# Differential attention between two top-2 mixture-of-experts passes with layer normalisation

A Trainium2 kernel in raw Bass, and a series of changes to it. Each change is traced through the code, then its result is given.

The kernel runs one program per engine and orders all of them with semaphores; the `Steps` helper adds a wait after an instruction whose result the same engine needs next. Tokens are routed to experts, scattered as rows to DRAM by Pool, processed in `SLOTS` tiles per pass by PE, ACT and DVE, and merged back, once before the attention over four batches and once after it. Every layer normalisation has an index `n`: DVE writes mean and variance to `mv[n % LN]` and counts `ln_stats`, Pool computes scale and bias in `rstd(n)` and counts `ln_rstd`, and ACT or DVE applies them. At the end SP loads the expert results into `zs[b]`, ACT weighs the first result in `weigh`, DVE adds the target and the second result, and the normalised sum is added to `x`. The last two batches run this tail in halves, and SP stores each finished piece once `x_done` has reached its count.

## The inputs

The reference program's inputs, by name, type and shape:

~~~text
L0_attn_x: float32 [4, 1024, 128]
L0_attn_w_q12: float32 [128, 256]
L0_attn_w_k12: float32 [128, 256]
L0_attn_w_v: float32 [128, 128]
L0_attn_lambda_q1: float32 [128]
L0_attn_lambda_k1: float32 [128]
L0_attn_lambda_q2: float32 [128]
L0_attn_lambda_k2: float32 [128]
L0_ffn_Wr: float32 [8, 128]
L0_ffn_br: float32 [8]
L0_ffn_W1: float32 [8, 512, 128]
L0_ffn_b1: float32 [8, 512]
L0_ffn_W2: float32 [8, 128, 512]
L0_ffn_b2: float32 [8, 128]
L0_ffn_gamma: float32 [128]
L0_ffn_beta: float32 [128]
~~~

## The kernel

This version passes the check below. Parts that the changes do not touch are left out, as marked.

~~~python
import concourse.bass as bass
from concourse import mybir
import itertools
from contextlib import ExitStack
F32 = mybir.dt.float32
F32R = mybir.dt.float32r
I32 = mybir.dt.int32
ALU = mybir.AluOpType
ACT = mybir.ActivationFunctionType
AX_X = mybir.AxisListType.X
PE, DVE, ACTE = mybir.EngineType.PE, mybir.EngineType.DVE, mybir.EngineType.Activation
P = 128
class Steps:
    def __init__(self, eng, sem):
        self.eng, self.sem, self.n = eng, sem, 0
    def then(self, ins):
        ins.then_inc(self.sem, 1)
        self.n += 1
        self.eng.wait_ge(self.sem, self.n)
def macaron_kernel(nc, x_in, w_q12, w_k12, w_v, lq1, lk1, lq2, lk2, Wr, br, W1, b1, W2, b2, gamma, beta, out):
    BATCHES, S, D = x_in.shape
    E, F, _ = W1.shape
    TB = S // P
    NT = BATCHES * TB
    N = BATCHES * S
    FC = F // P
    PAIRS = 2 * TB
    GB = BATCHES // 2
    GN = GB * S
    REGION = GN + P
    ROW = D + 1
    GSLOTS = 2 * GN // P + E - 1
    SLOTS = 2 * GSLOTS
    RING = 16
    EPS = 1e-5
    SCALE = float(D) ** -0.25
    LAMBDA_INIT = 0.8
    OUT_GAIN = (1.0 - LAMBDA_INIT) ** -2
    QG = 4
    assert D == P and S == TB * P and F % P == 0 and SLOTS % 2 == 0 and FC % 2 == 0 and TB % QG == 0
    rows = [nc.dram_tensor(f"rows{g}", [E * REGION + P, ROW], F32).ap() for g in range(2)]
    yrows = [nc.dram_tensor(f"yrows{g}", [GSLOTS * P, D], F32).ap() for g in range(2)]
    results = nc.dram_tensor("results", [2 * N, D], F32).ap()
    ctx = ExitStack()
    with ctx:
        def sb(name, cols, dt=F32, parts=P):
            return ctx.enter_context(nc.sbuf_tensor(name, [parts, cols], dt))
        def sem(name):
            return ctx.enter_context(nc.semaphore(name))
        banks = ctx.enter_context(nc.psum_tensor("banks", [P, 8 * 512], F32))
        def bank(i, a=0, b=512):
            return banks[:, i * 512 + a:i * 512 + b]
# ... lines 53 to 55 left out
        BLOCK = B2_AT + D
# ... lines 57 to 68 left out
        LN = 4
# ... lines 70 to 72 left out
        G = E * TB
# ... lines 74 to 81 left out
        GT = GN // P
# ... lines 83 to 100 left out
        def lent(n):
            at[0] += n
            return scratch[:, at[0] - n:at[0]]
# ... lines 104 to 109 left out
        def lent_z(n):
            zat[0] += n
            return zb[0:1, zat[0] - n:zat[0]]
# ... lines 113 to 116 left out
        eidf, offf, roff = lent_z(GSLOTS), lent_z(GSLOTS), lent_z(GSLOTS)
        zs = [zb, xmh[:, :].bitcast(F32), xml[:, :].bitcast(F32), scratch[:, 0:PAIRS * D]]
        sums = [sum_r, xn[0], xn[1], scratch[:, 5 * S + (2 * TB * QG - TB) * P:]]
        nb = sb("nb", 2 * TB)
        l1, l2 = sb("l1", TB), sb("l2", TB)
# ... lines 122 to 124 left out
        (router_loaded, router_ready, w_loaded, small_loaded, masks_made, pool_step, dve_step, wT_ps, w1_sb, w2_sb, wr_ps,
         lam_in, lam_ps, lam_exp, ln_stats, ln_rstd, rows_ready, rows_copied, tgtT_ps, tgtT_sb, logits_ps, lg_read,
         gap_ready, gap_exp, cnt_ready, prefix_ps, slots_ready, table_ready, pads_sent,
         xT_ps, xT_sb, hT_ps, hT_sb, y_ps, y_sb,
         z_used, xn_ready, xnT_ps, xnTh_sb, xnTl_sb, qkT_ps, qkT_sb, M_ps, M_sb, xm_ps, xmh_sb, xml_sb,
         s_ps, nb_ready, p_ready, diff_ready, dT_ps, dT_sb, oT_ps, oT_sb, o_ps, values_added, beta_added,
         ss_ready, so_ready, weighted, scaled, x_done, stored) = (sem(n) for n in (
            "router_loaded", "router_ready", "w_loaded", "small_loaded", "masks_made", "pool_step", "dve_step", "wT_ps",
            "w1_sb", "w2_sb", "wr_ps", "lam_in", "lam_ps", "lam_exp", "ln_stats", "ln_rstd", "rows_ready",
            "rows_copied", "tgtT_ps", "tgtT_sb", "logits_ps", "lg_read", "gap_ready", "gap_exp", "cnt_ready",
            "prefix_ps", "slots_ready", "table_ready", "pads_sent", "xT_ps", "xT_sb",
            "hT_ps", "hT_sb", "y_ps", "y_sb", "z_used", "xn_ready",
            "xnT_ps", "xnTh_sb", "xnTl_sb", "qkT_ps", "qkT_sb", "M_ps", "M_sb", "xm_ps", "xmh_sb", "xml_sb",
            "s_ps", "nb_ready", "p_ready", "diff_ready", "dT_ps", "dT_sb", "oT_ps", "oT_sb", "o_ps",
            "values_added", "beta_added", "ss_ready", "so_ready", "weighted", "scaled", "x_done", "stored"))
        zs_loaded = [sem(f"zs_loaded{b}") for b in range(BATCHES)]
        zs_rest = [sem(f"zs_rest{b}") for b in range(GB, BATCHES)]
        counts_ready = sem("counts_ready")
        found_rows = sem("found_rows")
        hT_first, w1_first, w1_rest = sem("hT_first"), sem("w1_first"), sem("w1_rest")
        x_loaded = [sem(f"x_loaded{b}") for b in range(BATCHES)]
        xt_loaded = [sem(f"xt_loaded{r}") for r in range(RING)]
        rows_sent = [sem(f"rows_sent{par}") for par in range(2)]
        went_by = sem("went_by")
        z_loaded = [sem(f"z_loaded{h}") for h in range(2)]
        y_sent = [sem(f"y_sent{r}") for r in range(RING)]
        y_written = [sem(f"y_written{r}") for r in range(RING)]
        x_v = x_in.rearrange("b (p j) d -> b p (j d)", p=P)
        out_v = out.rearrange("b (p j) d -> b p (j d)", p=P)
        results_v = results.rearrange("(b p j) d -> b p (j d)", p=P, b=BATCHES)
        row_places = [t.rearrange("p (j k r) -> p j k r", j=TB, k=2)
                      for t in (rowbuf[:, 0:TB * 2 * ROW], rowbuf[:, TB * 2 * ROW:], more_rows[:, 0:TB * 2 * ROW], more_rows[:, TB * 2 * ROW:])]
        def rows_bank(a):
            return 6 if a < BATCHES else 7
        def xT_of(T):
            return xT[:, T % 2 * P:(T % 2 + 1) * P]
        def staged(T, c, n=1):
            return w1s[:, T % 2 * F + c * P:T % 2 * F + (c + n) * P]
        def hT_at(T, c):
            return bank(2 + 2 * (T % 2) + 2 * c // FC, c % (FC // 2) * P, (c % (FC // 2) + 1) * P)
        def hT_of(T, c):
            return hT[:, (T % 2 * FC + c) * P:(T % 2 * FC + c + 1) * P]
        def y_at(T):
            return bank((6, 1)[T % 2], 0, D)
        def values_bank(b, g):
            return 7 if (b, g) == (BATCHES - 1, GROUPS - 1) else 6
        def rows_of(p, b):
            return row_places[b % 2 if p else b]
        mv = [mvs[:, i * 2 * TB:(i + 1) * 2 * TB].rearrange("p (j c) -> p j c", c=2) for i in range(LN)]
        rs, nm = ([t[:, i * TB:(i + 1) * TB] for i in range(LN)] for t in (rss, nms))
        blocks_v = blocks[:, :].rearrange("p (e c) -> p e c", e=E)
        dest_v = dest[:, :].rearrange("p (t k) -> p t k", k=2)
# ... lines 177 to 179 left out
        def by_expert(t):
            return t[:, :].rearrange("p (e t) -> p e t", e=E)
        def by_tile(t):
            return t[:, :].rearrange("p (e t) -> p t e", e=E)
        def over_experts(t):
            return t[:, :].unsqueeze(2).broadcast_to([P, TB, E])
        def over_tiles(t):
            return t[:, :].unsqueeze(2).broadcast_to([P, E, TB])
# ... lines 188 to 192 left out
        def sent(T, r):
            return 16 * -(-(T - r) // RING)
        def y_gone(T):
            r = T % RING
            return (y_written[r], sent(T, r)) if T - RING < SLOTS else (y_sent[r], sent(T, r) - sent(SLOTS, r))
        N_SMALL = 10
        GROUPS = TB // QG
        Y_BEHIND = 12
        BETA_AT = 18
        FIND_AT = (8, GSLOTS + 1)
        GATHER_AT = GSLOTS + 1
        MERGE_AT = GATHER_AT + 9
        MERGING = dict(zip(range(6), [1] * 6)) | {9: 2, 10: 2, 11: 2, 12: 1, 13: 2, 14: 2, 16: 1, 17: 1, 18: 1, 19: 1, 20: 2, 21: 2, 22: 1}
        STATS_AT, TURN_AT = 2, 10
        CHOOSE_AT = TURN_AT + 4
        ROWS_AT = 19
        LAST_AT, LAST_BY = GSLOTS + 9, 9
        def halves_of(tiles):
            return range(tiles * TB // 2, (tiles + 1) * TB // 2)
        def choose_tile(b):
            return 0 if b == BATCHES - 1 else 2
        def wait_apart(eng, *waits):
            for sem, v in waits:
                eng.wait_ge(sem, v)
            eng.sem_inc(went_by, 1)
        block = ctx.enter_context(nc.Block())
        @block.sync
        def _(sp):
# ... lines 221 to 227 left out
            for i, l in enumerate((lq1, lk1, lq2, lk2)):
                sp.dma_start(lamv[:, i:i + 1], l.rearrange("(d a) -> d a", a=1)).then_inc(small_loaded, 16)
            sp.dma_start(gammab[:, :], gamma.partition_broadcast(P)).then_inc(small_loaded, 16)
            sp.dma_start(betab[:, :], beta.partition_broadcast(P)).then_inc(small_loaded, 16)
            sp.dma_start(blocks_v[:, :, B2_AT:BLOCK], b2.partition_broadcast(P)).then_inc(small_loaded, 16)
# ... lines 233 to 235 left out
            def pad(g, e):
                at = sp.value_load(carry_i[0:1, g * E + e:g * E + e + 1], min_val=0, max_val=E * REGION)
                sp.dma_start(rows[g][bass.ds(at, P), :], padrows[:, :]).then_inc(pads_sent, 16)
# ... lines 239 to 256 left out
            def all_sent(g):
                for r in range(RING):
                    sp.wait_ge(y_sent[r], sent(SLOTS + GSLOTS * (g + 1), r) - sent(SLOTS, r))
# ... lines 260 to 280 left out
            for s in range(SLOTS):
# ... lines 282 to 285 left out
                if s == GSLOTS:
                    group_ready(1, 1)
                load(1, s)
                if s == GSLOTS + RING - 1:
                    all_sent(0)
                    for b in range(GB):
                        sp.dma_start(zs[b][:, :], results_v[b]).then_inc(zs_loaded[b], 16)
            all_sent(1)
            for b in range(GB, BATCHES):
                for h in range(2):
                    c = slice(h * TB * D, (h + 1) * TB * D)
                    sp.dma_start(zs[b][:, c], results_v[b][:, c]).then_inc((zs_loaded[b], zs_rest[b - GB])[h], 16)
            for b in range(GB):
                sp.wait_ge(x_done, b + 1)
                sp.dma_start(out_v[b], x[:, b * TB * D:(b + 1) * TB * D]).then_inc(stored, 16)
            for i in range(2 * GB):
                sp.wait_ge(x_done, GB + i + 1)
                c = slice(i % 2 * TB * D // 2, (i % 2 + 1) * TB * D // 2)
                sp.dma_start(out_v[GB + i // 2][:, c], x[:, (GB + i // 2) * TB * D:][:, c]).then_inc(stored, 16)
            sp.wait_ge(stored, 16 * 3 * GB)
        @block.gpsimd
        def _(pool):
            steps = Steps(pool, pool_step)
            pool.memset(ident[:, :], 0.0)
            pool.memset(upper[:, :], 1.0)
            pool.memset(ones[:, :], 1.0)
            pool.memset(nhalf[:, :], -0.5)
            pool.memset(onesE[:, :], 1.0)
            pool.memset(padrows[:, :], 0.0)
# ... lines 315 to 319 left out
            steps.then(pool.iota(sidx[:, :], [[1, GSLOTS]], base=0, channel_multiplier=0, allow_small_or_imprecise_dtypes=True))
            pool.affine_select(out=ident[:, :], in_=ident[:, :], compare_op=ALU.not_equal, fill=1.0, base=0,
                               pattern=[[-1, P]], channel_multiplier=1)
            pool.affine_select(out=upper[:, :], in_=upper[:, :], compare_op=ALU.is_gt, fill=0.0, base=0,
                               pattern=[[1, P]], channel_multiplier=-1)
            pool.iota(padrows[:, D:ROW].bitcast(I32), [[0, 1]], base=2 * N, channel_multiplier=1)
            steps.then(pool.affine_select(out=by_expert(segm), in_=by_expert(segm), compare_op=ALU.not_equal, fill=0.0, base=0,
                                          pattern=[[0, E], [1, TB]], channel_multiplier=0))
            pool.nop().then_inc(masks_made, 1)
            def rstd(n, tiles=range(TB)):
                c = slice(tiles[0], tiles[-1] + 1)
                rs_n, nm_n = rs[n % LN][:, c], nm[n % LN][:, c]
                wait_apart(pool, (ln_stats, n + 1))
                steps.then(pool.tensor_scalar(rs_n, mv[n % LN][:, c, 1], EPS, 0.0, ALU.add, ALU.add))
                steps.then(pool.tensor_tensor(rs_n, rs_n, nhalf[:, c], ALU.pow))
                steps.then(pool.tensor_tensor(nm_n, mv[n % LN][:, c, 0], rs_n, ALU.mult))
                pool.tensor_scalar(nm_n, nm_n, -1.0, 0.0, ALU.mult, ALU.add).then_inc(ln_rstd, 1)
            def scatter(p, b, pieces=range(2 * TB)):
                if pieces[0] == 0:
                    wait_apart(pool, (slots_ready, BATCHES * p + b + 1), (rows_copied, BATCHES * p + b + 1))
                for i in pieces:
                    j, k = i // 2, i % 2
                    pool.indirect_dma_start(rows[b // GB], bass.IndirectOffsetOnAxis(slot_v[:, b, j, k:k + 1], 0),
                                            rows_of(p, b)[:, j, k, :], None).then_inc(rows_sent[b % 2], 16)
            def gather(b, pieces):
                for i in pieces:
# ... lines 346 to 352 left out
            def all_written(g):
                for r in range(RING):
                    wait_apart(pool, (y_written[r], sent(GSLOTS * (g + 1), r)))
            def send(s):
                T = SLOTS + s
# ... lines 358 to 362 left out
            def value_scale(b, g):
                pool.wait_ge(ss_ready, GROUPS * b + g + 1)
                part = slice(g * QG, (g + 1) * QG)
                steps.then(pool.tensor_scalar(so[:, part], ss[:, part], OUT_GAIN / D, OUT_GAIN * EPS, ALU.mult, ALU.add))
                steps.then(pool.tensor_tensor(so[:, part], so[:, part], nhalf[:, 0:QG], ALU.pow))
                pool.tensor_tensor(so[:, part], so[:, part], r1[:, part], ALU.mult).then_inc(so_ready, 1)
            for b in range(BATCHES):
                rstd(b)
            for b in range(GB):
                scatter(0, b)
            for s in range(SLOTS):
# ... lines 374 to 381 left out
                if s in (MERGE_AT + 12, MERGE_AT + 22):
                    rstd(BATCHES + (s - MERGE_AT - 12) // 10)
            all_written(1)
            n = BATCHES + 2
            for b in range(BATCHES):
# ... lines 387 to 389 left out
                if after:
                    rstd(n)
                    n += 1
                if last:
                    value_scale(b - 1, 1)
                    rstd(n)
                    n += 1
                if after:
                    if b < 2:
                        gather(b + 2, range(4))
                    rstd(n)
                    n += 1
                if b < 2:
# ... lines 403 to 411 left out
            scatter(1, BATCHES - 2, range(6, 12))
            rstd(n)
            scatter(1, BATCHES - 2, range(12, PAIRS))
            for s in range(SLOTS):
                send(s)
                if ROWS_AT <= s < ROWS_AT + TB:
                    i = 2 * (s - ROWS_AT)
                    scatter(1, BATCHES - 1, range(i, i + 2))
                if s in (LAST_AT + 15, LAST_AT + LAST_BY + 15):
                    rstd(4 * BATCHES + (s - LAST_AT - 15) // LAST_BY)
            for i in range(2 * GB):
                rstd(4 * BATCHES + GB + i, halves_of(i % 2))
        @block.scalar
        def _(act):
            act.dma_start(wr[:, :], Wr).then_inc(router_loaded, 16)
            act.dma_start(b1r, b1.rearrange("e (c f) -> (e c) f", f=P)).then_inc(router_loaded, 16)
            act.dma_start(brb[:, :], br.partition_broadcast(P)).then_inc(router_loaded, 16)
            def weights(experts):
                for g in experts:
                    act.wait_ge(wT_ps, 2 * g + 1)
                    act.activation(blocks_v[:, g, 0:F], bank(g % 2), ACT.Copy).then_inc(w1_sb, 1)
            def normalise(dst, src, n, tiles=range(TB)):
                act.wait_ge(ln_rstd, n + 1)
                for j in tiles:
                    ins = act.activation(dst(j), src[:, j * D:(j + 1) * D], ACT.Identity, scale=rs[n % LN][:, j:j + 1], bias=nm[n % LN][:, j:j + 1])
                return ins
            def make_rows(p, b, n, tiles=range(TB)):
                if p:
                    act.wait_ge(rows_sent[b % 2], 16 * PAIRS * (BATCHES // 2 + b // 2))
                ins = normalise(lambda j: rows_of(p, b)[:, j, 0, 0:D], x[:, b * TB * D:(b + 1) * TB * D], n, tiles)
                if tiles[-1] == TB - 1:
                    ins.then_inc(rows_ready, 1)
            def make_xn(b, n, tiles=range(TB)):
                ins = normalise(lambda j: xn[b % 2][:, j * D:(j + 1) * D], x[:, b * TB * D:(b + 1) * TB * D], n, tiles)
                if tiles[-1] == TB - 1:
                    ins.then_inc(xn_ready, 1)
            def copy_rows(p, b):
                act.wait_ge(rows_ready, BATCHES * p + b + 1)
                rb = rows_of(p, b)[:, :, 0, 0:D]
                act.activation(rows_of(p, b)[:, :, 1, 0:D], rb, ACT.Copy)
                act.activation(tgt[:, b * TB * D:(b + 1) * TB * D].rearrange("p (j d) -> p j d", j=TB), rb, ACT.Copy).then_inc(rows_copied, 1)
            def copy_tgtT(a, i):
                act.wait_ge(tgtT_ps, 2 * a + i + 1)
                act.activation(tgtT[:, i * 512:(i + 1) * 512], bank(rows_bank(a)), ACT.Copy).then_inc(tgtT_sb, 1)
# ... lines 456 to 475 left out
            def step(p, s):
                t = SLOTS * p + s
                if s + 2 < SLOTS:
                    e_at[s + 2] = expert_offset(ACTE, s + 2)
                    copy_xT(t + 2)
                    stage_first(t + 2, e_at[s + 2])
                if 0 <= s + 1 < SLOTS:
                    relu_first(t + 1, e_at.pop(s + 1))
# ... lines 484 to 506 left out
            def attention(b, n):
# ... lines 508 to 520 left out
                for i in range(TB):
# ... lines 522 to 528 left out
                    if i == TB - 1:
# ... lines 530 to 536 left out
                        if after:
                            make_xn(b + 1, n + after + last, halves_of(1))
                    probabilities(i, 0)
                    if after and i == TB - 1:
# ... lines 541 to 552 left out
                    if after and i in (2, 3):
                        ins = normalise(lambda j: sum_r[:, j * D:(j + 1) * D], sum_r, n, halves_of(i - 2))
                        if i == 3:
                            ins.then_inc(scaled, 1)
                    if last and after and i in (4, 5):
                        make_rows(1, b - 1, n + after, halves_of(i - 4))
                    if last and not after and i == 4:
                        make_rows(1, b - 1, n)
                    if after and i == 6:
                        make_xn(b + 1, n + after + last, halves_of(0))
                if after:
                    copy_xm(b + 1)
                    squares(b, 0)
                else:
                    o_copy(b, 0)
                    gap(a)
                    squares(b, 0)
                    copy_rows(1, b - 1)
                if last and after:
                    copy_tgtT(a, 1)
                dT_copy(b, TB - 2)
                return n + 2 * after + last
            def weigh(f, tiles):
                act.wait_ge(zs_loaded[f], 16)
                if f >= GB and tiles[0]:
                    act.wait_ge(zs_rest[f - GB], 16)
                for j in tiles:
                    c = (f * TB + j) * 2
                    ins = act.activation(sums[f][:, j * D:(j + 1) * D], zs[f][:, 2 * j * D:(2 * j + 1) * D], ACT.Copy, scale=wts[:, c:c + 1])
                if tiles[-1] == TB - 1 or f >= GB:
                    ins.then_inc(weighted, 1)
            def rescale(f, tiles):
                n = 4 * BATCHES + (f if f < GB else 2 * f - GB + tiles[0] * 2 // TB)
                ins = normalise(lambda j: sums[f][:, j * D:(j + 1) * D], sums[f], n, tiles)
                if tiles[-1] == TB - 1 or f >= GB:
                    ins.then_inc(scaled, 1)
            def turned_rows(p, b, n):
                make_rows(p, b, n)
                for i in range(2):
                    copy_tgtT(BATCHES * p + b, i)
                copy_rows(p, b)
            act.wait_ge(masks_made, 1)
            act.activation(ss[:, :], nhalf[:, :], ACT.Identity)
            act.wait_ge(wr_ps, 1)
            for b in range(BATCHES):
# ... lines 598 to 618 left out
            for s in range(-2, SLOTS):
# ... lines 620 to 633 left out
                if s == GSLOTS - 1:
                    act.wait_ge(table_ready, 4)
                for f in range(GB):
                    weight = s - LAST_AT - 4 * f
                    if 0 <= weight < 4:
                        weigh(f, range(2 * weight, 2 * weight + 2))
                    scale = s - LAST_AT - 18 - LAST_BY * f
                    if 0 <= scale < 2:
                        rescale(f, range(4 * scale, 4 * scale + 4))
            weigh(2, halves_of(0))
            weigh(2, halves_of(1))
            weigh(3, halves_of(0))
            rescale(2, halves_of(0))
            weigh(3, halves_of(1))
            rescale(2, halves_of(1))
            rescale(3, halves_of(0))
        @block.tensor
        def _(pe):
            def three(o, ah, al, bh, bl):
                pe.matmul(o, ah, bh, start=True, stop=False)
                pe.matmul(o, ah, bl, start=False, stop=False)
                return pe.matmul(o, al, bh, start=False, stop=True)
            def router_weights():
                pe.wait_ge(masks_made, 1)
                pe.wait_ge(router_loaded, 48)
# ... lines 659 to 721 left out
            def step(p, s):
                t = SLOTS * p + s
                if s + 2 < SLOTS:
                    turn_x(t + 2)
                    w_at[s + 2] = expert_offset(PE, s + 2)
                if 0 <= s + 1 < SLOTS:
                    first(t + 1)
                if s >= 0:
                    second(t, w_at.pop(s))
# ... lines 731 to 878 left out
        def _(dve):
# ... lines 880 to 896 left out
            def minus_lambda():
                dve.wait_ge(lam_exp, 1)
                steps.then(dve.tensor_tensor(nlam[:, :], lame[:, 1:2], lame[:, 0:1], ALU.subtract))
                steps.then(dve.tensor_scalar(nlam[:, :], nlam[:, :], -LAMBDA_INIT, None, ALU.add))
            def linked(ins):
                ins.then_inc(dve_step, 1)
                steps.n += 1
                wait_apart(dve, (dve_step, steps.n))
            def tile_stats(st, src, tiles=range(TB)):
                for j in tiles:
                    ins = dve.bn_stats(st[:, j * 6:(j + 1) * 6], src(j))
                return ins
            def batch_stats(st, n):
                for j in range(TB):
                    ins = dve.bn_aggr(mv[n % LN][:, j, :], st[:, j * 6:(j + 1) * 6])
                ins.then_inc(ln_stats, 1)
            def x_tile(b):
                return lambda j: x[:, (b * TB + j) * D:(b * TB + j + 1) * D]
            def sum_tile(j):
                return sum_r[:, j * D:(j + 1) * D]
            def x_stats(b, n):
                if n:
                    dve.wait_ge(ln_stats, n)
                linked(tile_stats(st_x, x_tile(b)))
                batch_stats(st_x, n)
# ... lines 922 to 924 left out
            def choose(a):
                dve.wait_ge(lg_read, a + 1)
                for m, oh in ((m1, oh1), (m2, oh2)):
                    steps.then(dve.tensor_reduce(m[:, :], by_tile(lg), AX_X, ALU.max))
                    steps.then(dve.tensor_tensor(by_tile(eq), by_tile(lg), over_experts(m), ALU.is_equal))
                    yield
                    steps.then(dve.tensor_tensor(eq[:, :], eq[:, :], first[:, :], ALU.mult))
                    steps.then(dve.tensor_reduce(kk[:, :], by_tile(eq), AX_X, ALU.max))
                    yield
                    steps.then(dve.tensor_tensor(by_tile(oh), by_tile(eq), over_experts(kk), ALU.is_equal))
                    if oh is oh1:
                        steps.then(dve.scalar_tensor_tensor(lg[:, :], oh1[:, :], -3.0e38, lg[:, :], ALU.mult, ALU.add))
                        yield
                dve.tensor_tensor(cnt[:, :], oh1[:, :], oh2[:, :], ALU.add).then_inc(cnt_ready, 1)
                dve.tensor_tensor(ex[:, :], m2[:, :], m1[:, :], ALU.subtract).then_inc(gap_ready, 1)
                yield
            def place(a, b):
                par, p = b % 2, a // BATCHES
                if p:
                    dve.wait_ge(rows_sent[par], 16 * PAIRS * (a // 2))
                dve.tensor_copy(rows_of(p, b)[:, :, :, D].bitcast(I32), dest_v[:, b * TB:(b + 1) * TB, :])
                dve.wait_ge(gap_exp, a + 1)
                steps.then(dve.tensor_scalar(den[:, :], ex[:, :], 1.0, None, ALU.add))
                w = wts[:, b * 2 * TB:(b + 1) * 2 * TB].rearrange("p (t k) -> p t k", k=2)
                steps.then(dve.reciprocal(den[:, :], den[:, :]))
                dve.tensor_copy(w[:, :, 0], den[:, :])
                dve.tensor_tensor(w[:, :, 1], ex[:, :], den[:, :], ALU.mult)
                yield
                dve.wait_ge(prefix_ps, a + 1)
                totals = bank(7, G, 2 * G)
                steps.then(dve.tensor_tensor_scan(run[:, :], segm[:, :], totals, 0.0, ALU.mult, ALU.add))
                steps.then(dve.tensor_tensor(pos[:, :], run[:, :], totals, ALU.subtract))
                yield
                steps.then(dve.tensor_tensor(pos[:, :], pos[:, :], bank(7, 0, G), ALU.add))
                steps.then(dve.tensor_tensor(by_expert(pos), by_expert(pos), over_tiles(carry), ALU.add))
                yield
                steps.then(dve.tensor_tensor(carry[:, :], carry[:, :], by_expert(run)[:, :, TB - 1], ALU.add))
                sf = slotf[:, b * PAIRS:(b + 1) * PAIRS]
                sv = sf.rearrange("p (t k) -> p t k", k=2)
                for k, oh in enumerate((oh1, oh2)):
                    steps.then(dve.tensor_tensor(eq[:, :], oh[:, :], pos[:, :], ALU.mult))
                    steps.then(dve.tensor_reduce(sv[:, :, k], by_tile(eq), AX_X, ALU.add))
                    yield
                dve.tensor_copy(slot[:, b * PAIRS:(b + 1) * PAIRS], sf).then_inc(slots_ready, 1)
                yield
            def at_once(pieces):
                for _ in pieces:
                    pass
# ... lines 973 to 976 left out
            def table(g):
                mine = slice(g * GSLOTS, (g + 1) * GSLOTS)
                dve.tensor_copy(carry_i[:, g * E:(g + 1) * E], carry[:, :]).then_inc(counts_ready, 1)
                steps.then(dve.tensor_tensor(carry[:, :], carry[:, :], base[:, :], ALU.subtract))
                yield
                c1 = cmp1[:, :].rearrange("p (e t) -> p e t", e=E)
                steps.then(dve.tensor_tensor(c1, carry[:, :].unsqueeze(2).broadcast_to([P, E, GT]),
                                             tile128[:, :].unsqueeze(1).broadcast_to([P, E, GT]), ALU.is_gt))
                steps.then(dve.tensor_reduce(ntile[:, :], c1, AX_X, ALU.add))
                dve.tensor_scalar(shift[:, g * E:(g + 1) * E], ntile[:, :], float(P), float(REGION), ALU.mult, ALU.subtract)
                steps.then(dve.tensor_tensor_scan(tend[:, :], onesE[:, :], ntile[0:1, :], 0.0, ALU.mult, ALU.add))
                yield
                c2 = cmp2[:, :].rearrange("p (s e) -> p s e", e=E)
                steps.then(dve.tensor_tensor(c2, sidx[:, :].unsqueeze(2).broadcast_to([1, GSLOTS, E]),
                                             tend[:, :].unsqueeze(1).broadcast_to([1, GSLOTS, E]), ALU.is_ge))
                steps.then(dve.tensor_reduce(eidf[:, :], c2, AX_X, ALU.add))
                yield
                steps.then(dve.tensor_tensor(c2, c2, ntile[0:1, :].unsqueeze(1).broadcast_to([1, GSLOTS, E]), ALU.mult))
                steps.then(dve.tensor_reduce(offf[:, :], c2, AX_X, ALU.add))
                yield
                steps.then(dve.tensor_tensor(offf[:, :], sidx[:, :], offf[:, :], ALU.subtract))
                steps.then(dve.tensor_scalar(offf[:, :], offf[:, :], float(P), None, ALU.mult))
                yield
                steps.then(dve.scalar_tensor_tensor(roff[:, :], eidf[:, :], float(REGION), offf[:, :], ALU.mult, ALU.add))
                dve.tensor_scalar(row_of[:, mine], roff[:, :], float(E * REGION), None, ALU.min)
                steps.then(dve.tensor_scalar(block_at[:, mine], eidf[:, :], float(E - 1), float(BLOCK), ALU.min, ALU.mult))
                dve.tensor_copy(carry[:, :], base[:, :]).then_inc(table_ready, 1)
                yield
# ... lines 1005 to 1038 left out
            def step(p, s):
                t = SLOTS * p + s
                if s >= 1:
                    add_b2(t - 1, e_at.pop(s - 1))
                if s + 2 < SLOTS:
                    e_at[s + 2] = expert_offset(DVE, s + 2)
                    stage_rest(t + 2, e_at[s + 2])
                if 0 <= s + 1 < SLOTS:
                    relu_rest(t + 1, e_at[s + 1])
            def w(b, j, k):
                c = (b * TB + j) * 2 + k
                return wts[:, c:c + 1]
            def first_result(b, tiles, z, r):
# ... lines 1052 to 1054 left out
                return ins
            def second_result(b, tiles, z, r):
                for j in tiles:
                    rj = r[:, j * D:(j + 1) * D]
                    ins = dve.scalar_tensor_tensor(rj, z[:, (2 * j + 1) * D:(2 * j + 2) * D], w(b, j, 1), rj, ALU.mult, ALU.add)
                return ins
            def columns(b, piece, pieces):
                n = TB * D // pieces
                return slice(b * TB * D + piece * n, b * TB * D + (piece + 1) * n)
# ... lines 1064 to 1071 left out
            def gain(r):
                for q in range(2):
                    rq = r[:, columns(0, q, 2)].rearrange("p (j d) -> p j d", d=D)
                    steps.then(dve.tensor_tensor(rq, rq, gammab[:, :].unsqueeze(1).broadcast_to([P, TB // 2, D]), ALU.mult))
                    yield
            def merge_add(b):
                dve.wait_ge(scaled, b)
                at_once(gain(sum_r))
                dve.wait_ge(beta_added, b + 1)
# ... lines 1081 to 1084 left out
            def merge_tiles(b, tiles):
                h = tiles[0] * 2 // TB
                dve.wait_ge(z_loaded[h], 16 * TB * (b + 1))
                steps.then(first_result(b, tiles, zb, sum_r))
                second_result(b, tiles, zb, sum_r).then_inc(z_used, 1)
                dve.wait_ge(z_used, 2 * b + h + 1)
                return tile_stats(st_r, sum_tile, tiles)
            def center(n, r, tiles=range(TB)):
                dve.wait_ge(ln_stats, n + 1)
                for j in tiles:
                    rj = r[:, j * D:(j + 1) * D]
                    ins = dve.scalar_tensor_tensor(rj, rj, mv[n % LN][:, j, 0:1], gammab[:, :], ALU.subtract, ALU.mult)
                steps.then(ins)
            def add_centered(b, n, r, tiles=range(TB)):
                dve.wait_ge(ln_rstd, n + 1)
                for j in tiles:
                    xj = x_tile(b)(j)
                    ins = dve.scalar_tensor_tensor(xj, r[:, j * D:(j + 1) * D], rs[n % LN][:, j:j + 1], xj, ALU.mult, ALU.add)
                return ins
            def first_merge(n):
                pairs = [range(j, j + 2) for j in range(0, TB, 2)]
                for h in range(2):
# ... lines 1107 to 1117 left out
                    for t in half:
# ... lines 1119 to 1121 left out
                        yield
                batch_stats(st_r, n)
                yield
                for t in pairs:
                    center(n, sum_r, t)
                    yield
                for t in pairs:
                    steps.then(add_centered(0, n, sum_r, t))
                    yield
                for t in pairs:
                    ins = tile_stats(st_x, x_tile(0), t)
                    if t is pairs[-1]:
                        linked(ins)
                    yield
                batch_stats(st_x, n + 1)
                yield
            def last_route(n):
                b, a = BATCHES - 1, 2 * BATCHES - 1
                add_values(b, 1)
                yield
                for t in (range(0, TB // 2), range(TB // 2, TB)):
                    ins = tile_stats(st_x, x_tile(b), t)
                    if t[-1] == TB - 1:
                        linked(ins)
                    yield
                batch_stats(st_x, n)
                yield
            def last_sums(b, n):
                pairs = [range(j, j + 2) for j in range(0, TB, 2)]
                dve.wait_ge(weighted, b + 1)
                for q in range(2):
                    steps.then(dve.tensor_tensor(sums[b][:, columns(0, q, 2)], sums[b][:, columns(0, q, 2)], tgt[:, columns(b, q, 2)], ALU.add))
                    yield
                for t in pairs:
                    steps.then(second_result(b, t, zs[b], sums[b]))
                    yield
                dve.wait_ge(ln_stats, n)
                for t in pairs:
                    ins = tile_stats(st_r, lambda j: sums[b][:, j * D:(j + 1) * D], t)
                    if t is pairs[-1]:
                        linked(ins)
                    yield
                batch_stats(st_r, n)
                yield
            def half_sums(b, h, n):
                tiles = halves_of(h)
                c = columns(0, h, 2)
                dve.wait_ge(weighted, GB + 2 * (b - GB) + h + 1)
                steps.then(dve.tensor_tensor(sums[b][:, c], sums[b][:, c], tgt[:, columns(b, h, 2)], ALU.add))
                steps.then(second_result(b, tiles, zs[b], sums[b]))
                dve.wait_ge(ln_stats, n)
                linked(tile_stats(st_r, lambda j: sums[b][:, j * D:(j + 1) * D], tiles))
                for j in tiles:
                    ins = dve.bn_aggr(mv[n % LN][:, j, :], st_r[:, j * 6:(j + 1) * 6])
                ins.then_inc(ln_stats, 1)
            def half_add(b, h):
                r, xb = sums[b][:, columns(0, h, 2)], x[:, columns(b, h, 2)]
                dve.wait_ge(scaled, BATCHES + GB + 2 * (b - GB) + h)
                rq = r.rearrange("p (j d) -> p j d", d=D)
                steps.then(dve.tensor_tensor(rq, rq, gammab[:, :].unsqueeze(1).broadcast_to([P, TB // 2, D]), ALU.mult))
                dve.tensor_tensor(xb, xb, r, ALU.add).then_inc(x_done, 1)
            def last_add(b):
                dve.wait_ge(scaled, BATCHES + b)
                yield from gain(sums[b])
                for q in range(2):
                    c = columns(b, q, 2)
                    ins = dve.tensor_tensor(x[:, c], x[:, c], sums[b][:, columns(0, q, 2)], ALU.add)
                    if q:
                        ins.then_inc(x_done, 1)
                    yield
            def xnT_rest(b):
                dve.wait_ge(xnTh_sb, b + 1)
                dve.tensor_tensor(xnTl[:, :], banks[:, 4 * 512:6 * 512], xnTh[:, :].bitcast(F32), ALU.subtract).then_inc(xnTl_sb, 1)
            def xm_rest(b):
                for m in range(4):
                    h = slice(m * 512, (m + 1) * 512)
                    dve.wait_ge(xmh_sb, 4 * b + m + 1)
                    dve.tensor_tensor(xml[:, h], bank(m), xmh[:, h].bitcast(F32), ALU.subtract).then_inc(xml_sb, 1)
# ... lines 1200 to 1207 left out
            def attention(b, n):
                def maxima(i):
                    for m in range(2):
                        c = slice(2 * i + m, 2 * i + m + 1)
                        dve.wait_ge(s_ps, 2 * (TB * b + i) + m + 1)
                        dve.tensor_reduce(nb[:, c], banks[:, 2 * m * 512:(2 * m + 2) * 512], AX_X, ALU.max, negate=True).then_inc(nb_ready, 1)
                def difference(i):
                    c = slice(i, i + 1)
                    dve.wait_ge(p_ready, 2 * (TB * b + i) + 2)
                    if i % QG == QG - 1:
# ... lines 1218 to 1271 left out
            for b in range(BATCHES):
# ... lines 1273 to 1276 left out
                if b == 1:
                    at_once(table(0))
                    minus_lambda()
                    dve.wait_ge(qkT_ps, 1)
                    dve.tensor_copy(qkwT[:, :], bank(4)).then_inc(qkT_sb, 1)
            at_once(table(1))
            dve.wait_ge(M_ps, 1)
            steps.then(dve.tensor_scalar(Mh[:, :], bank(3, 0, 2 * D), SCALE, None, ALU.mult))
# ... lines 1285 to 1290 left out
            for s in range(-2, SLOTS + 1):
# ... lines 1292 to 1297 left out
                for _ in range(MERGING.get(s - MERGE_AT, 0)):
                    next(merging, None)
            at_once(merging)
            xnT_rest(0)
            xm_rest(0)
            n += 2
            for b in range(BATCHES):
                n = attention(b, n)
            a = 2 * BATCHES - 1
            routing = last_route(n)
            choosing, placing, tabling = choose(a), place(a, BATCHES - 1), table(1)
            ending = [last_sums(b, n + 1 + b) for b in range(GB)]
            adding = [last_add(b) for b in range(GB)]
            for s in range(-2, SLOTS + 1):
                step(1, s)
                if s >= STATS_AT:
                    next(routing, None)
                if s == TURN_AT + 3:
                    read_logits(a)
                if CHOOSE_AT <= s < CHOOSE_AT + 3:
                    next(choosing, None)
                    next(choosing, None)
# ... lines 1320 to 1324 left out
                for f in range(GB):
                    if LAST_AT + 5 + LAST_BY * f <= s < LAST_AT + 16 + LAST_BY * f:
                        next(ending[f], None)
                    if LAST_AT + 20 + LAST_BY * f <= s < LAST_AT + 24 + LAST_BY * f:
                        next(adding[f], None)
                if GSLOTS - 8 <= s < GSLOTS - 8 + 2 * BATCHES:
                    next(last_betas)
            for f in range(GB):
                at_once(adding[f])
            n += GB + 1
            half_sums(2, 0, n)
            half_sums(2, 1, n + 1)
            half_sums(3, 0, n + 2)
            half_add(2, 0)
            half_sums(3, 1, n + 3)
            half_add(2, 1)
            center(n + 3, sums[3], halves_of(1))
            half_add(3, 0)
            add_centered(3, n + 3, sums[3], halves_of(1)).then_inc(x_done, 1)
_INS = ['L0_attn_x', 'L0_attn_w_q12', 'L0_attn_w_k12', 'L0_attn_w_v', 'L0_attn_lambda_q1', 'L0_attn_lambda_k1',
        'L0_attn_lambda_q2', 'L0_attn_lambda_k2', 'L0_ffn_Wr', 'L0_ffn_br', 'L0_ffn_W1', 'L0_ffn_b1', 'L0_ffn_W2',
        'L0_ffn_b2', 'L0_ffn_gamma', 'L0_ffn_beta']
_OUTS = [((4, 1024, 128), 'float32')]
def kernel(**inputs):
    import numpy as _np
    import concourse.bacc as _bacc
    from concourse import mybir as _mybir
    from concourse.bass_utils import run_bass_kernel_spmd as _run
    nc = _bacc.Bacc("TRN2", target_bir_lowering=False, num_devices=1)
    arrays, args = {}, []
    for name in _INS:
        a = _np.ascontiguousarray(inputs[name])
        arrays[f"in_{name}_dram"] = a
        args.append(nc.dram_tensor(f"in_{name}_dram", a.shape, _mybir.dt.from_np(a.dtype), kind="ExternalInput").ap())
    for i, (shape, dtype) in enumerate(_OUTS):
        dt = _mybir.dt.from_np(_np.dtype(dtype))
        args.append(nc.dram_tensor(f"out_{i}_dram", shape, dt, kind="ExternalOutput").ap())
# ... lines 1362 to 1365 left out
~~~

## The check

Each version is built for the chip and then run in the instruction-level simulator with its race detector on. The run must end, and the outputs must be finite and agree with the reference within bounds. A version can fail by a data race (a PSUM bank conflict among them), a semaphore race, a deadlock, NaN or inf, wrong values, a read of memory that it has not written, or a refusal by the build. The simulator fills memory that was never written with NaN and refuses most reads of bytes that still belong to an earlier tile.

## Change 1, to the kernel above

~~~diff
--- before.py
+++ after.py
@@ -138,7 +138,6 @@
             "s_ps", "nb_ready", "p_ready", "diff_ready", "dT_ps", "dT_sb", "oT_ps", "oT_sb", "o_ps",
             "values_added", "beta_added", "ss_ready", "so_ready", "weighted", "scaled", "x_done", "stored"))
         zs_loaded = [sem(f"zs_loaded{b}") for b in range(BATCHES)]
-        zs_rest = [sem(f"zs_rest{b}") for b in range(GB, BATCHES)]
         counts_ready = sem("counts_ready")
         found_rows = sem("found_rows")
         hT_first, w1_first, w1_rest = sem("hT_first"), sem("w1_first"), sem("w1_rest")
@@ -292,17 +291,11 @@
                         sp.dma_start(zs[b][:, :], results_v[b]).then_inc(zs_loaded[b], 16)
             all_sent(1)
             for b in range(GB, BATCHES):
-                for h in range(2):
-                    c = slice(h * TB * D, (h + 1) * TB * D)
-                    sp.dma_start(zs[b][:, c], results_v[b][:, c]).then_inc((zs_loaded[b], zs_rest[b - GB])[h], 16)
-            for b in range(GB):
+                sp.dma_start(zs[b][:, :], results_v[b]).then_inc(zs_loaded[b], 16)
+            for b in range(BATCHES):
                 sp.wait_ge(x_done, b + 1)
                 sp.dma_start(out_v[b], x[:, b * TB * D:(b + 1) * TB * D]).then_inc(stored, 16)
-            for i in range(2 * GB):
-                sp.wait_ge(x_done, GB + i + 1)
-                c = slice(i % 2 * TB * D // 2, (i % 2 + 1) * TB * D // 2)
-                sp.dma_start(out_v[GB + i // 2][:, c], x[:, (GB + i // 2) * TB * D:][:, c]).then_inc(stored, 16)
-            sp.wait_ge(stored, 16 * 3 * GB)
+            sp.wait_ge(stored, 16 * BATCHES)
         @block.gpsimd
         def _(pool):
             steps = Steps(pool, pool_step)
@@ -419,8 +412,8 @@
                     scatter(1, BATCHES - 1, range(i, i + 2))
                 if s in (LAST_AT + 15, LAST_AT + LAST_BY + 15):
                     rstd(4 * BATCHES + (s - LAST_AT - 15) // LAST_BY)
-            for i in range(2 * GB):
-                rstd(4 * BATCHES + GB + i, halves_of(i % 2))
+            rstd(4 * BATCHES + 2)
+            rstd(4 * BATCHES + 3)
         @block.scalar
         def _(act):
             act.dma_start(wr[:, :], Wr).then_inc(router_loaded, 16)
@@ -574,17 +567,14 @@
                 return n + 2 * after + last
             def weigh(f, tiles):
                 act.wait_ge(zs_loaded[f], 16)
-                if f >= GB and tiles[0]:
-                    act.wait_ge(zs_rest[f - GB], 16)
                 for j in tiles:
                     c = (f * TB + j) * 2
                     ins = act.activation(sums[f][:, j * D:(j + 1) * D], zs[f][:, 2 * j * D:(2 * j + 1) * D], ACT.Copy, scale=wts[:, c:c + 1])
-                if tiles[-1] == TB - 1 or f >= GB:
+                if tiles[-1] == TB - 1:
                     ins.then_inc(weighted, 1)
             def rescale(f, tiles):
-                n = 4 * BATCHES + (f if f < GB else 2 * f - GB + tiles[0] * 2 // TB)
-                ins = normalise(lambda j: sums[f][:, j * D:(j + 1) * D], sums[f], n, tiles)
-                if tiles[-1] == TB - 1 or f >= GB:
+                ins = normalise(lambda j: sums[f][:, j * D:(j + 1) * D], sums[f], 4 * BATCHES + f, tiles)
+                if tiles[-1] == TB - 1:
                     ins.then_inc(scaled, 1)
             def turned_rows(p, b, n):
                 make_rows(p, b, n)
@@ -640,13 +630,9 @@
                     scale = s - LAST_AT - 18 - LAST_BY * f
                     if 0 <= scale < 2:
                         rescale(f, range(4 * scale, 4 * scale + 4))
-            weigh(2, halves_of(0))
-            weigh(2, halves_of(1))
-            weigh(3, halves_of(0))
-            rescale(2, halves_of(0))
-            weigh(3, halves_of(1))
-            rescale(2, halves_of(1))
-            rescale(3, halves_of(0))
+            for f in range(GB, BATCHES):
+                weigh(f, range(TB))
+            rescale(2, range(TB))
         @block.tensor
         def _(pe):
             def three(o, ah, al, bh, bl):
@@ -1163,23 +1149,6 @@
                     yield
                 batch_stats(st_r, n)
                 yield
-            def half_sums(b, h, n):
-                tiles = halves_of(h)
-                c = columns(0, h, 2)
-                dve.wait_ge(weighted, GB + 2 * (b - GB) + h + 1)
-                steps.then(dve.tensor_tensor(sums[b][:, c], sums[b][:, c], tgt[:, columns(b, h, 2)], ALU.add))
-                steps.then(second_result(b, tiles, zs[b], sums[b]))
-                dve.wait_ge(ln_stats, n)
-                linked(tile_stats(st_r, lambda j: sums[b][:, j * D:(j + 1) * D], tiles))
-                for j in tiles:
-                    ins = dve.bn_aggr(mv[n % LN][:, j, :], st_r[:, j * 6:(j + 1) * 6])
-                ins.then_inc(ln_stats, 1)
-            def half_add(b, h):
-                r, xb = sums[b][:, columns(0, h, 2)], x[:, columns(b, h, 2)]
-                dve.wait_ge(scaled, BATCHES + GB + 2 * (b - GB) + h)
-                rq = r.rearrange("p (j d) -> p j d", d=D)
-                steps.then(dve.tensor_tensor(rq, rq, gammab[:, :].unsqueeze(1).broadcast_to([P, TB // 2, D]), ALU.mult))
-                dve.tensor_tensor(xb, xb, r, ALU.add).then_inc(x_done, 1)
             def last_add(b):
                 dve.wait_ge(scaled, BATCHES + b)
                 yield from gain(sums[b])
@@ -1306,8 +1275,8 @@
             a = 2 * BATCHES - 1
             routing = last_route(n)
             choosing, placing, tabling = choose(a), place(a, BATCHES - 1), table(1)
-            ending = [last_sums(b, n + 1 + b) for b in range(GB)]
-            adding = [last_add(b) for b in range(GB)]
+            ending = [last_sums(b, n + 1 + b) for b in range(BATCHES)]
+            adding = [last_add(b) for b in range(BATCHES)]
             for s in range(-2, SLOTS + 1):
                 step(1, s)
                 if s >= STATS_AT:
@@ -1331,16 +1300,11 @@
                     next(last_betas)
             for f in range(GB):
                 at_once(adding[f])
-            n += GB + 1
-            half_sums(2, 0, n)
-            half_sums(2, 1, n + 1)
-            half_sums(3, 0, n + 2)
-            half_add(2, 0)
-            half_sums(3, 1, n + 3)
-            half_add(2, 1)
-            center(n + 3, sums[3], halves_of(1))
-            half_add(3, 0)
-            add_centered(3, n + 3, sums[3], halves_of(1)).then_inc(x_done, 1)
+            at_once(ending[2])
+            at_once(ending[3])
+            center(n + BATCHES, sums[BATCHES - 1])
+            at_once(adding[2])
+            add_centered(BATCHES - 1, n + BATCHES, sums[BATCHES - 1]).then_inc(x_done, 1)
 _INS = ['L0_attn_x', 'L0_attn_w_q12', 'L0_attn_w_k12', 'L0_attn_w_v', 'L0_attn_lambda_q1', 'L0_attn_lambda_k1',
         'L0_attn_lambda_q2', 'L0_attn_lambda_k2', 'L0_ffn_Wr', 'L0_ffn_br', 'L0_ffn_W1', 'L0_ffn_b1', 'L0_ffn_W2',
         'L0_ffn_b2', 'L0_ffn_gamma', 'L0_ffn_beta']
~~~

The change replaces the half-batch tail for the last two batches with whole-batch loads, sums, statistics, scaling, adds and stores, and deletes `zs_rest`, `half_sums` and `half_add`. Two things are to be checked: whether the `rstd`, `rescale` and `center` indices match the `ln_stats` counts that `last_sums` produces, and whether each `x_done` count that the stores await implies that batch's `x` is final.

In the kernel above, `n += GB + 1` on DVE yields the 18 at which Pool's half calls begin, so `n` is 15 before it. `last_sums(b, n + 1 + b)` thus uses 16 to 19, and batches 2 and 3 bring `ln_stats` to 19 and 20. `rstd(4 * BATCHES + 2)` and `rstd(4 * BATCHES + 3)` await exactly these, `rescale(2, range(TB))` uses 18, and `center` and `add_centered` get 15 + 4 = 19. Each of the two closing `weigh` calls adds one to `weighted`, giving the 3 and 4 that `last_sums` awaits, and both calls precede `rescale` on ACT, so no wait closes a circle.

`last_add` counts `x_done` on its second half only. The Trainium skill's PSUM page calls the VectorE queue strict FIFO, so the first half goes ahead of the counted one, and the passing kernel above already stores batches 0 and 1 whole on this same count. `adding[0]` to `adding[2]` make 1, 2 and 3; `adding[3]` is never advanced, and the last add of `add_centered` makes 4. Batch 2's add waits for `scaled` 6, which `rescale(2, ...)` supplies. Four stores give the awaited 64.

Verdict: it passes the check.

Result: the version passed the check.

## Change 2, on top of change 1

This one passes the check and is taken as given; a later change starts from it.

~~~diff
--- before.py
+++ after.py
@@ -138,6 +138,7 @@
             "s_ps", "nb_ready", "p_ready", "diff_ready", "dT_ps", "dT_sb", "oT_ps", "oT_sb", "o_ps",
             "values_added", "beta_added", "ss_ready", "so_ready", "weighted", "scaled", "x_done", "stored"))
         zs_loaded = [sem(f"zs_loaded{b}") for b in range(BATCHES)]
+        zs_rest = [sem(f"zs_rest{b}") for b in range(GB, BATCHES)]
         counts_ready = sem("counts_ready")
         found_rows = sem("found_rows")
         hT_first, w1_first, w1_rest = sem("hT_first"), sem("w1_first"), sem("w1_rest")
@@ -319,14 +320,12 @@
             steps.then(pool.affine_select(out=by_expert(segm), in_=by_expert(segm), compare_op=ALU.not_equal, fill=0.0, base=0,
                                           pattern=[[0, E], [1, TB]], channel_multiplier=0))
             pool.nop().then_inc(masks_made, 1)
-            def rstd(n, tiles=range(TB)):
-                c = slice(tiles[0], tiles[-1] + 1)
-                rs_n, nm_n = rs[n % LN][:, c], nm[n % LN][:, c]
+            def rstd(n):
                 wait_apart(pool, (ln_stats, n + 1))
-                steps.then(pool.tensor_scalar(rs_n, mv[n % LN][:, c, 1], EPS, 0.0, ALU.add, ALU.add))
-                steps.then(pool.tensor_tensor(rs_n, rs_n, nhalf[:, c], ALU.pow))
-                steps.then(pool.tensor_tensor(nm_n, mv[n % LN][:, c, 0], rs_n, ALU.mult))
-                pool.tensor_scalar(nm_n, nm_n, -1.0, 0.0, ALU.mult, ALU.add).then_inc(ln_rstd, 1)
+                steps.then(pool.tensor_scalar(rs[n % LN], mv[n % LN][:, :, 1], EPS, 0.0, ALU.add, ALU.add))
+                steps.then(pool.tensor_tensor(rs[n % LN], rs[n % LN], nhalf[:, :], ALU.pow))
+                steps.then(pool.tensor_tensor(nm[n % LN], mv[n % LN][:, :, 0], rs[n % LN], ALU.mult))
+                pool.tensor_scalar(nm[n % LN], nm[n % LN], -1.0, 0.0, ALU.mult, ALU.add).then_inc(ln_rstd, 1)
             def scatter(p, b, pieces=range(2 * TB)):
                 if pieces[0] == 0:
                     wait_apart(pool, (slots_ready, BATCHES * p + b + 1), (rows_copied, BATCHES * p + b + 1))
~~~

## Change 3, to the kernel above

~~~diff
--- before.py
+++ after.py
@@ -419,8 +419,8 @@
                     scatter(1, BATCHES - 1, range(i, i + 2))
                 if s in (LAST_AT + 15, LAST_AT + LAST_BY + 15):
                     rstd(4 * BATCHES + (s - LAST_AT - 15) // LAST_BY)
-            for i in range(2 * GB):
-                rstd(4 * BATCHES + GB + i, halves_of(i % 2))
+            rstd(4 * BATCHES + 2)
+            rstd(4 * BATCHES + 3)
         @block.scalar
         def _(act):
             act.dma_start(wr[:, :], Wr).then_inc(router_loaded, 16)
~~~

The change replaces the four half-batch `rstd` calls at the end of the Pool program with two full-width calls. Two things are to be checked: whether `ln_rstd` reaches every count that the closing `rescale` calls and `add_centered` wait for, and whether each full-width `rstd` reads only `mv` columns that hold the statistics for its `n`.

Each `rstd` call adds one to `ln_rstd`, on its last instruction. The calls inside Pool's last slot loop take indices 16 and 17, and the two new ones take 18 and 19, so the count ends at 20. ACT's closing `rescale` calls use `4 * BATCHES` plus `2 * f - GB + tiles[0] * 2 // TB`: 18 for `rescale(2, halves_of(0))`, 19 for its second half, 20 for `rescale(3, halves_of(0))`. `normalise` waits for `n + 1`, that is 19, 20 and 21. The first two are met; 21 needs one more call, and Pool's program is over, so ACT stays parked.

`scaled` then stands at 7. `half_add(3, 0)` waits for 4 + 2 + 2 + 0 = 8, so DVE parks before `add_centered`. `x_done` stays at 4, and SP waits for 5 at `i` = 2.

`half_sums(2, 0, ...)` writes tiles 0 to 3 of slot 2, `half_sums(2, 1, ...)` tiles 4 to 7 of slot 3. The full-width calls also read older columns, but `rescale` uses only its own half of the result. The missing count alone stops the kernel.

Verdict: it deadlocks.

Result: the version deadlocked.

~~~text
DeadlockException: Deadlock detected!
simulate(): machine quiescent with 15 timeline(s) still parked — deadlock:
  Core 0: ACT is stuck at I-9990 (Activation, kernel.py:436): ln_rstd (Sem115) is 20 and must be >= 21. Everything found on this core that adds to it has run; PL I-4927 (TensorScalarPtr, kernel.py:336) is the last in pr
~~~

## Change 4, on top of change 2

~~~diff
--- before.py
+++ after.py
@@ -138,7 +138,6 @@
             "s_ps", "nb_ready", "p_ready", "diff_ready", "dT_ps", "dT_sb", "oT_ps", "oT_sb", "o_ps",
             "values_added", "beta_added", "ss_ready", "so_ready", "weighted", "scaled", "x_done", "stored"))
         zs_loaded = [sem(f"zs_loaded{b}") for b in range(BATCHES)]
-        zs_rest = [sem(f"zs_rest{b}") for b in range(GB, BATCHES)]
         counts_ready = sem("counts_ready")
         found_rows = sem("found_rows")
         hT_first, w1_first, w1_rest = sem("hT_first"), sem("w1_first"), sem("w1_rest")
@@ -569,11 +568,12 @@
                 for j in tiles:
                     c = (f * TB + j) * 2
                     ins = act.activation(sums[f][:, j * D:(j + 1) * D], zs[f][:, 2 * j * D:(2 * j + 1) * D], ACT.Copy, scale=wts[:, c:c + 1])
-                if tiles[-1] == TB - 1:
+                if tiles[-1] == TB - 1 or f >= GB:
                     ins.then_inc(weighted, 1)
             def rescale(f, tiles):
-                ins = normalise(lambda j: sums[f][:, j * D:(j + 1) * D], sums[f], 4 * BATCHES + f, tiles)
-                if tiles[-1] == TB - 1:
+                n = 4 * BATCHES + (f if f < GB else 2 * f - GB + tiles[0] * 2 // TB)
+                ins = normalise(lambda j: sums[f][:, j * D:(j + 1) * D], sums[f], n, tiles)
+                if tiles[-1] == TB - 1 or f >= GB:
                     ins.then_inc(scaled, 1)
             def turned_rows(p, b, n):
                 make_rows(p, b, n)
~~~

The change deletes `zs_rest`, makes `weigh` and `rescale` signal on every call for late batches, and computes the statistics index in `rescale` by a half-batch formula. Two things are to be checked: whether that index selects the slot that `rstd` filled for the batch being rescaled, and whether `weighted` and `scaled` reach the counts that `last_sums` and `last_add` await only once their data is complete.

The tail calls `rescale(2, range(TB))` once, with `f` = 2 and `tiles[0]` = 0. The new expression gives 16 + (4 - 2 + 0) = 18, and Pool's `rstd(4 * BATCHES + 2)` is also 18. That call waits for `ln_stats` 19, reached when `last_sums` has aggregated all eight tiles of batch 2, and it fills all eight columns of slot 2. `normalise` waits for `ln_rstd` 19 and reads those columns. Batches 0 and 1 keep 16 and 17, and batch 3 passes through `center` and `add_centered`, never through `rescale`.

`weigh` receives `range(TB)` for batches 2 and 3, where `tiles[-1]` is 7 and the first condition already holds. The added `or f >= GB` makes no second increment, and `weighted` reaches 3 and 4 on the eighth activation of each. `scaled` gets three in the attention, under the `after` that also guards `make_xn(b + 1, ...)`, then one each from batches 0, 1 and 2: 6, the `BATCHES + b` that `last_add(2)` awaits. The deleted `zs_rest` stands in no increment or wait; the loads and `weigh` use `zs_loaded`.

Verdict: it passes the check.

Result: the version passed the check.
